# A change to a kernel

A Trainium2 kernel in raw Bass. Each change is traced through the code before it is run; then its result is given, and at the end why.

## The inputs

The reference program's inputs, by name, type and shape:

~~~text
x: float32 [3125, 128]
src: int32 [53125]
dst: int32 [53125]
edge_attr_32: float32 [53125, 32]
L0_gnn_W: float32 [128, 128]
L0_gnn_att: float32 [256]
L0_gnn_bias: float32 [128]
L1_gnn_Wq: float32 [128, 128]
L1_gnn_bq: float32 [128]
L1_gnn_Wk: float32 [128, 128]
L1_gnn_bk: float32 [128]
L1_gnn_Wv: float32 [128, 128]
L1_gnn_bv: float32 [128]
L1_gnn_We: float32 [32, 8]
L1_gnn_be: float32 [8]
L1_gnn_Wo: float32 [128, 128]
L1_gnn_bo: float32 [128]
L1_gnn_gamma: float32 [128]
L1_gnn_beta: float32 [128]
~~~

## The kernel

This version passes the check below. Parts that the changes do not touch are left out, as marked.

~~~python
from contextlib import ExitStack
import concourse.bass as bass
from concourse import mybir
F32 = mybir.dt.float32
BF16 = mybir.dt.bfloat16
I32 = mybir.dt.int32
ALU = mybir.AluOpType
ACT = mybir.ActivationFunctionType
AX = mybir.AxisListType
NODES, EDGES, F, ED, H = 3125, 53125, 128, 32, 8
DH = F // H
P = 128
BN = 125
BLOCKS = NODES // BN
TILES = -(-EDGES // P)
FULL = EDGES // P
REST = EDGES - FULL * P
GV = P // H
GROUPS = -(-(TILES + BLOCKS - 1) // GV)
VISITS = GROUPS * GV
# ... lines 21 to 25 left out
QV = 4
VP = 112
VK = VISITS // VP
GK = VP // GV
SLOT = DH + 2
W0 = F + H
W1 = 2 * F
ROW = 2 * P + 2
ATTR_C = 16
AG = -(-TILES // ATTR_C)
PAD_DST = 4000
BIG = float(2 ** 100)
LOW = -BIG
# ... lines 39 to 44 stand in the diff
def gnn_kernel(nc, x, src, dst, edge_attr, w0, att, bias0, wq, bq, wk, bk, wv, bv, we, be, wo, bo, gamma,
               beta, out):
    ctx = ExitStack()
    def sb(name, shape, dt=F32):
        return ctx.enter_context(nc.sbuf_tensor(name, shape, dt))
    def sem(name):
        return ctx.enter_context(nc.semaphore(name))
    def wait(eng, s, value):
        if not isinstance(value, int) or value > 0:
            if isinstance(s, Signal):
                eng.wait_ge(s.s, s.base + value)
            else:
                eng.wait_ge(s, value)
    with ctx:
        edge_rows = nc.dram_tensor("edge_rows", (TILES + 1, ROW), I32, kind="Internal").ap()
# ... lines 60 to 63 left out
        xs = sb("xs", [BN, BLOCKS, F])
        hn = sb("hn", [BN, BLOCKS, F])
        h0b = sb("h0b", [P, VISITS * H])
        h0 = h0b[0:BN, 0:BLOCKS * W0].rearrange("p (b f) -> p b f", f=W0)
        ebias = h0b[:, 0:VISITS * H].rearrange("p (v h) -> p v h", h=H)
        nd = sb("nd", [BN, BLOCKS, 2 * H])
        nd3 = sb("nd3", [BN, BLOCKS, 3, 2 * H], BF16)
        acc = sb("acc", [BN, BLOCKS, H * SLOT])
# ... lines 72 to 74 left out
        G = sb("G", [P, UNROLL, GV, W1])
# ... lines 76 to 79 left out
        work2 = G[0:BN, :, :, :].rearrange("p u v f -> p (u v f)")[:, BLOCKS * F:2 * BLOCKS * F].rearrange(
            "p (b f) -> p b f", f=F)
        bias_v = G[0:VP, :, :, :].rearrange("p u v f -> p (u v f)")[:, 8192:8192 + VK * P * H].rearrange(
            "p (k e h) -> p k e h", k=VK, h=H)
        rows_i = G[0:VP, :, :, :].rearrange("p u v f -> p (u v f)")[:, 0:VK * ROW].bitcast(I32).rearrange(
            "p (k r) -> p k r", k=VK)
        S = sb("S", [P, UNROLL, GV, BN])
        ST_ = sb("ST", [P, GV, P])
        ST = ST_[0:BN, :, :]
        ST_b = ST_[0:BN, :, :].rearrange("p v e -> p (v e)").bitcast(BF16)[:, 0:GV * P].rearrange("p (v e) -> p v e", v=GV)
        PV = sb("PV", [P, GV, H, SLOT])
# ... lines 91 to 95 left out
        def views(tensor, start, shapes):
            made, at = [], start
            for parts, shape, dt in shapes:
                size = 1
                for d in shape:
                    size *= d
                v = tensor[0:parts, at:at + size]
                if dt is not F32:
                    v = v.bitcast(dt)
                names = "abc"[:len(shape)]
                made.append(v.rearrange(f"p ({' '.join(names)}) -> p {' '.join(names)}", **dict(zip(names, shape)))
                            if len(shape) > 1 else v)
                at += size
# ... lines 109 to 117 stand in the diff
            (BN, (6, BLOCKS * H), F32), (VP, (VK, ROW), F32)))
        nst = nst_.rearrange("p k (b h) -> p k b h", h=H)
        pen = sb("pen", [P, GROUPS, P + 1], BF16)
        pcur = sb("pcur", [P, UNROLL, P + 1], BF16)
        idx_all = sb("idx_all", [P, VISITS + UNROLL * GV], I32)
        idx_stage = sb("idx_stage", [P, UNROLL, GV], I32)
# ... lines 124 to 144 left out
        attrT = sb("attrT", [P, QV * P])
        ident = sb("ident", [P, P])
        ones = sb("ones", [P, P])
# ... lines 148 to 156 stand in the diff
        Hsel = sb("Hsel", [P, H])
        E0 = sb("E0", [P, H])
        pad_i = sb("pad_i", [1, 2, P + 2], I32)
        FL = sb("FL", [TILES // QV, 2, QV])
        vstat = sb("vstat", [VP, 10, VK])
        tidx = sb("tidx", [VP, VK], I32)
        chain_b = sb("chain_b", [VP, 2, VK, H])
        w0n = sb("w0n", [F, F])
        attc = sb("attc", [P, 2])
        attblk = sb("attblk", [P, 2 * H])
        WA = sb("WA", [P, F + 2 * H])
        Wqkv = sb("Wqkv", [P, 3 * F])
        Wo = sb("Wo", [P, F])
        WeBD = sb("WeBD", [P, QV, H])
# ... lines 171 to 191 stand in the diff
        s_penfree = sem("pen_bank_free")
        s_idx0 = sem("first_indices")
        s_watt, s_wps, s_wc = sem("att_blocks"), sem("weights_products"), sem("weights_ready")
        s_tab = [sem("table0_out"), sem("table1_out")]
        s_ebout, s_ebin, s_ebt, s_ebe = sem("bias_rows_out"), sem("bias_rows_in"), sem("bias_transposed"), sem("bias_copied")
        s_ebfin = sem("bias_complete")
        s_out = sem("out_written")
        s_self, s_hp, s_kvb, s_hrelu, s_xbeta, s_norm, s_res = (sem(n) for n in (
# ... lines 200 to 206 stand in the diff
                         carry=GROUPS, u_done=GROUPS, hop2=GROUPS, cc_mul=GROUPS, cc_done=GROUPS, f_done=GROUPS,
                         m_done=GROUPS, dd_ready=2 * GROUPS, p_ready=GROUPS, ps_ready=GROUPS, pT=GROUPS, pcols=GROUPS,
                         pv_ready=QUARTERS, mm_done=SUMMED, acc_added=SUMMED, df=2 * GROUPS, r8_ready=GROUPS,
# ... lines 210 to 212 left out
        class Layer:
            def __init__(self, n):
                self.sem = {k: sem(f"{k}_{n}") for k in NODE_SEMS} | loop_sem
                self.base = {k: (n == 1) * v for k, v in LOOP_SEMS.items()}
            def __getitem__(self, k):
                return Signal(self.sem[k], self.base.get(k, 0))
        L = [Layer(0), Layer(1)]
# ... lines 220 to 223 left out
        NODE_SEMS = NODE_SEMS[:5]
# ... lines 225 to 245 left out
        def attr_done(q):
            return min(q + 1, AG) if isinstance(q, int) else q + 1
        def restages(g):
# ... lines 249 to 263 stand in the diff
                         dst[FULL * P - 1:EDGES].rearrange("(a c) -> a c", a=1)).then_inc(s_er, 16)
            sp.dma_start(edge_rows[0:1, P:P + 1], pad_i[0:1, 0, P:P + 1]).then_inc(s_er, 16)
            sp.dma_start(edge_rows[FULL:FULL + 1, REST:P], pad_i[0:1, 0, 0:P - REST]).then_inc(s_er, 16)
# ... lines 267 to 277 stand in the diff
                wait(sp, L[0]["feat_out"], n + 1)
                sp.dma_start(table0_v[:, b0:b0 + nb, :], h0[:, b0:b0 + nb, :]).then_inc(s_tab[0], 16)
            sp.wait_ge(s_tail, 32)
            sp.wait_ge(s_penfree, -(-GROUPS // 3))
            def step(g, u, i, new, mid, old):
                if not has_attr(g, new):
                    return
                wait(sp, a_T, g - UNROLL + 1)
                to = attr_in[:, u, :]
                for lo, hi in ((0, 112), (112, 127)):
                    sp.dma_start(to[lo:hi, :],
                                 bass.AP(tensor=edge_attr.tensor, offset=lo * TILES * ED + g * (ATTR_C * ED),
                                         ap=[[TILES * ED, hi - lo], [1, ATTR_C * ED]])).then_inc(s_attr[u], 16)
# ... lines 291 to 311 left out
        def _(pool):
            n = [0]
            Rep4 = Rep.rearrange("p r (v h) -> p r v h", h=H)
            def then(ins):
                n[0] += 1
                ins.then_inc(s_pool, 1)
                pool.wait_ge(s_pool, n[0])
            pool.memset(pad_i[0:1, 0, 0:P], 0).then_inc(s_pool, 1)
            pool.memset(pad_i[0:1, 0, P:P + 2], -1).then_inc(s_pool, 1)
            pool.memset(pad_i[0:1, 1, :], PAD_DST).then_inc(s_pool, 1)
            pool.memset(ones[:, :], 1.0).then_inc(s_pool, 1)
            n[0] = 4
            then(pool.memset(dst_nat, NODES - 1))
            pool.sem_inc(s_const, 1)
            pool.memset(ident[:, :], 0.0).then_inc(s_pool, 1)
            pool.memset(HselT[:, :, :], 0.0).then_inc(s_pool, 1)
            pool.memset(Rep, 0.0).then_inc(s_pool, 1)
            n[0] += 3
# ... lines 330 to 338 stand in the diff
                                    base=0, pattern=[[0, H]], channel_multiplier=1))
            pool.sem_inc(s_const, 1)
            then(pool.affine_select(out=HselT[:, :, :], in_=HselT[:, :, :], compare_op=ALU.not_equal, fill=1.0,
                                    base=0, pattern=[[0, GV], [-1, H]], channel_multiplier=1))
            then(pool.affine_select(out=Rep4, in_=Rep4, compare_op=ALU.not_equal, fill=1.0,
                                    base=0, pattern=[[-GV, GK], [-1, GV], [0, H]], channel_multiplier=1))
            for t, w, k in ((headmask, H, DH), (Vsel, GV, H)):
                then(pool.affine_select(out=t[:, :], in_=ones[:, 0:w], compare_op=ALU.is_ge, fill=0.0,
                                        base=0, pattern=[[-k, w]], channel_multiplier=1))
                then(pool.affine_select(out=t[:, :], in_=t[:, :], compare_op=ALU.is_ge, fill=0.0,
                                        base=k - 1, pattern=[[k, w]], channel_multiplier=-1))
            pool.sem_inc(s_const, 1)
            pool.wait_ge(s_er, 160)
            pool.wait_ge(s_tidx, 1)
# ... lines 353 to 358 stand in the diff
                    wait(pool, s["idx_staged"], g - (UNROLL - 1))
                    for j in range(new):
                        wait(pool, s["pv_ready"], 4 * (g - UNROLL) + j + 1)
                        pool.sem_inc(s_go, 1)
                        for v in range(QV * j, QV * j + QV):
                            pool.indirect_dma_start(
                                G[:, u, v, 0:w], None, table,
                                bass.IndirectOffsetOnAxis(ap=idx_stage[:, u, v:v + 1], axis=0)
# ... lines 367 to 370 left out
            gathers(0, table0, W0)
# ... lines 372 to 383 left out
            for b0, nb in CHUNKS:
                wait(pool, L[1]["kv_copied"], b0 + nb)
                pool.tensor_tensor(kv[:, b0:b0 + nb, :], kv[:, b0:b0 + nb, :],
                                   rowv[:, 2:4, :].rearrange("p k f -> p (k f)").unsqueeze(1).to_broadcast([BN, nb, 2 * F]),
                                   ALU.add).then_inc(s_kvb, 1)
            pool.wait_ge(s_tab[1], 16 * len(CHUNKS))
            pool.wait_ge(s_ebt, VK * H)
# ... lines 391 to 393 left out
            for n, (b0, nb) in enumerate(CHUNKS):
                b = slice(b0, b0 + nb)
                pool.wait_ge(s_norm, n + 1)
# ... lines 397 to 414 stand in the diff
            act.wait_ge(s_vte, 2)
            act.activation(idx_stage[:, :, :].rearrange("p u v -> p (u v)"), idx_all[:, 0:UNROLL * GV], ACT.Copy).then_inc(s_idx0, 1)
            act.wait_ge(s_vt, 3)
            for k, w in enumerate((H * SLOT, F, 3 * 2 * H)):
                act.activation(offs[k], ex[0][0:1, 0:VISITS], ACT.Copy, scale=float(w)).then_inc(s_vte, 1)
            act.wait_ge(s_vt, 4)
            for k in range(2):
                to = chain_pen[:, k, :].rearrange("p (g v) -> p g v", v=GV)
                act.activation(to[:, :, ::-1] if k else to, bank[4 + k][0:H, 0:VISITS].rearrange("p (g v) -> p g v", v=GV),
                               ACT.Copy, scale=BIG).then_inc(s_vte, 1)
            act.wait_ge(s_vt, 5)
            act.activation(first_lid[:, :], sm[0:H, 256:256 + GROUPS], ACT.Copy).then_inc(s_vte, 1)
            def deviations(s, c, source, scrap):
                wait(act, s["xc"], c + 1)
                b0, nb = CHUNKS[c]
                for b in range(b0, b0 + nb):
                    last = act.activation(scrap[:, b, :], source[:, b, :], ACT.Square, bias=st[:, 1, b:b + 1],
                                          accum_out=st[:, 2, b:b + 1])
                last.then_inc(s.sem["sq"], 1)
            def root(s, c):
                wait(act, s["var"], c + 1)
                b0, nb = CHUNKS[c]
                act.activation(st[:, 4, b0:b0 + nb], st[:, 3, b0:b0 + nb], ACT.Sqrt).then_inc(s.sem["std"], 1)
            def transposed(s, n, used, count, rectify=True):
                wait(act, s["hT_ps"], n + 1)
# ... lines 440 to 465 stand in the diff
                wait(act, s_penfree, c - 1)
                act.activation(prod[:, c % 2, 0:ng * (P + 2)], ms[c % 2][:, 0:ng * (P + 2)], ACT.Copy,
                               scale=BIG).then_inc(s_pene, 1)
            def layer(n):
                s = L[n]
                pen_f = pen[:, :, :].rearrange("p g e -> p (g e)")
                def evac(g, j):
                    wait(act, s["t_done"], 4 * g + j + 1)
                    wait(act, s["expanded"], 4 * (g - 1) + j + 1)
                    act.activation((ST if n else ST_b)[:, QV * j:QV * j + QV, :],
                                   tp[j % 2][0:BN, :].rearrange("p (v e) -> p v e", v=QV), ACT.Copy).then_inc(s.sem["st_ready"], 1)
# ... lines 477 to 540 left out
                        act.activation(kv[:, b, :], feat_bank(b)[0:BN, F:3 * F], ACT.Copy).then_inc(L[1].sem["kv_copied"], 1)
# ... lines 542 to 546 left out
            def msgs_transposed(n):
# ... lines 548 to 550 left out
                act.activation(HT[:, n % 2, 0:nb * BN], tp[n % 2][:, 0:nb * BN], ACT.Copy).then_inc(s_fTe, 1)
            msgs_transposed(0)
            msgs_transposed(1)
            for k in range(len(CHUNKS) + 1):
                if k + 2 < len(CHUNKS):
                    msgs_transposed(k + 2)
                if k < len(CHUNKS):
                    deviations(F_, k, hn, work3)
                if k:
                    root(F_, k - 1)
        @block.tensor
# ... lines 562 to 578 stand in the diff
                last = pe.transpose(tp[0][:, VP * k:VP * k + VP], rows_f[:, k, 0:P], iv)
            last.then_inc(s_vt, 1)
            pe.wait_ge(s_vlid, 1)
            for k in range(VK):
                last = pe.transpose(tp[1][:, VP * k:VP * k + VP], lid_v[:, k, :], iv)
            last.then_inc(s_vt, 1)
            for k in range(VK):
                last = pe.matmul(ex[0][0:1, VP * k:VP * k + VP], vstat[:, 5, k:k + 1], iv, start=True, stop=True)
            last.then_inc(s_vt, 1)
            for m in range(2):
                for k in range(VK):
                    last = pe.matmul(bank[4 + m][0:H, VP * k:VP * k + VP],
                                     chain_b[:, m, k, :], iv, start=True, stop=True)
# ... lines 592 to 614 stand in the diff
                wait(pe, s_pene, c - 1)
                for g in range(3 * c, min(3 * c + 3, GROUPS)):
                    last = pe.matmul(ms[c % 2][:, (g % 3) * (P + 2):(g % 3 + 1) * (P + 2)],
                                     Rep[:, g % GK, :], rows_f[:, g // GK, P:ROW],
                                     start=True, stop=True)
                last.then_inc(s_pent, 1)
            def layer(n):
# ... lines 622 to 624 left out
                def one_hot_T(g, u, j):
                    wait(pe, s["S_ready"], 4 * g + j + 1)
                    wait(pe, s["st_ready"], 4 * g + j - 1)
                    for k in range(QV):
                        last = pe.transpose(tp[j % 2][0:BN, k * P:k * P + P], S[:, u, QV * j + k, :], ident[:, :])
# ... lines 630 to 657 left out
                def step(g, u, i, new, mid, old):
# ... lines 659 to 717 left out
                    if n == 0 and has_attr(g, new):
                        pe.wait_ge(s_attr[u], 48 * (i + 1))
                        wait(pe, a_Te, g)
                        for k in range(QV):
                            last = pe.transpose(ex[1][:, k * P:k * P + P], attr_in[:, u, k * P:k * P + P], ident[:, :])
                        last.then_inc(a_T, 1)
                    if mid:
# ... lines 725 to 728 left out
                        pe.transpose(sT[:, 2 * P:3 * P], EP[:, 0, :], ident[:, :]).then_inc(s.sem["pT"], 1)
                        wait(pe, s["r8_ready"], q + 1)
                        wait(pe, s["ohf_ready"], q + 1)
                        pe.matmul(sm[0:BN, 128:128 + H], OHF[:, :], R8[:, :], start=True, stop=True).then_inc(s.sem["al_mm"], 1)
                    if 2 * old > 7:
                        sums(g, u, 7)
                    if n == 0 and has_attr(g, new):
                        wait(pe, a_Te, g + 1)
                        wait(pe, a_out, g)
                        wait(pe, s["al_ready"], g)
                        for k in range(QV):
                            last = pe.matmul(sm[:, 256 + 32 * k:256 + 32 * k + 32], attrT[:, k * P:k * P + P],
# ... lines 741 to 747 stand in the diff
            for n, (b0, nb) in enumerate(CHUNKS):
                transposes(L[1], n, b0, nb)
                wait(pe, L[1]["hT"], n + 1)
                for k in range(nb):
                    wait(pe, L[1]["feat_out"], m - FEAT_BANKS + 1)
                    pe.matmul(feat_bank(m)[0:BN, 0:3 * F], HT[:, n % 2, k * BN:k * BN + BN], Wqkv[:, :],
                              start=True, stop=True).then_inc(L[1].sem["feat_done"], 1)
                    m += 1
            wait(pe, L[1]["feat_out"], BLOCKS)
            pe.wait_ge(s_ebin, 16 * VK)
# ... lines 758 to 762 left out
            for n, (b0, nb) in enumerate(CHUNKS):
                pe.wait_ge(s_fin_on, n + 1)
                wait(pe, s_fTe, n - 1)
                for k in range(nb):
                    last = pe.transpose(tp[n % 2][:, k * BN:k * BN + BN], work2[:, b0 + k, :], ident[0:BN, 0:BN])
                last.then_inc(s_fT, 1)
                pe.wait_ge(s_fTe, n + 1)
                wait(pe, s_fh, n - 1)
                for k in range(nb):
                    last = pe.matmul(ex[n % 2][0:BN, k * F:k * F + F], HT[:, n % 2, k * BN:k * BN + BN], Wo[:, :],
                                     start=True, stop=True)
                last.then_inc(s_fo, 1)
        @block.vector
        def _(ve):
            n_v = [0]
            def then(ins):
                n_v[0] += 1
# ... lines 780 to 829 stand in the diff
                ve.tensor_scalar(st[:, 1, b], st[:, 0, b], -1.0 / F, None, op0=ALU.mult).then_inc(s.sem["xc"], 1)
            def variance(s, c):
                b = slice(CHUNKS[c][0], sum(CHUNKS[c]))
                wait(ve, s["sq"], c + 1)
                ve.tensor_scalar(st[:, 3, b], st[:, 2, b], 1.0 / F, 1e-5, op0=ALU.mult, op1=ALU.add).then_inc(s.sem["var"], 1)
            def normalise(s, c, source, to):
                b0, nb = CHUNKS[c]
                wait(ve, s["std"], c + 1)
                then(ve.reciprocal(st[:, 5, b0:b0 + nb], st[:, 4, b0:b0 + nb]))
                for b in range(b0, b0 + nb):
# ... lines 840 to 872 stand in the diff
            ve.scalar_tensor_tensor(nd[:, :, H:2 * H], nst[:, 0, :, :], SLOPE, nst[:, 0, :, :], op0=ALU.mult,
                                    op1=ALU.max).then_inc(s_v, 1)
            n_v[0] += 1
            ve.wait_ge(s_v, n_v[0])
            then(ve.tensor_copy(nd3[:, :, 0, :], nd[:, :, :]))
            then(ve.tensor_tensor(nd[:, :, :], nd[:, :, :], nd3[:, :, 0, :], ALU.subtract))
# ... lines 879 to 884 stand in the diff
                d = prod[:, c % 2, 0:ng * (P + 2)].rearrange("p (g e) -> p g e", g=ng)
                ve.tensor_tensor(pen[:, 3 * c:3 * c + ng, :], d[:, :, 0:P + 1], d[:, :, 1:P + 2], ALU.subtract).then_inc(s_penfree, 1)
            ve.wait_ge(s_penfree, -(-GROUPS // 3))
            ve.wait_ge(s_vte, 8)
            ve.wait_ge(s_bz, 16)
            then(ve.tensor_tensor(xs[:, :, :], xs[:, :, :], rowv[:, 0, :].unsqueeze(1).to_broadcast([BN, BLOCKS, F]), ALU.add))
            def layer(n):
                s = L[n]
                k = 2 - n
                acc_f = acc[:, :, :].rearrange("p b f -> p (b f)")
# ... lines 895 to 1157 left out
                        ve.tensor_tensor(q_sb[:, b, :], feat_bank(b)[0:BN, 0:F], rowv[:, 1, :], ALU.add).then_inc(L[1].sem["feat_out"], 1)
# ... lines 1159 to 1193 left out
_OUTS = [((3125, 128), 'float32')]
# ... lines 1195 to 1210 left out
    got = tuple(r.results[0][f"out_{i}_dram"] for i in range(len(_OUTS)))
    return got[0]
~~~

## The check

Each version is built for the chip and then run in the instruction-level simulator with its race detector on. The run must end, and the outputs must be finite and agree with the reference within bounds. A version can fail by a data race, a semaphore race, a deadlock, NaN or inf, wrong values, a read of memory that it has not written, or a refusal by the build. The simulator fills memory that was never written with NaN and refuses most reads of bytes that still belong to an earlier tile.

## Change 1, to the kernel above

~~~diff
--- before.py
+++ after.py
@@ -39,6 +39,9 @@
 SLOPE = 0.2
 CHUNKS = [(s, min(3, BLOCKS - s)) for s in range(0, BLOCKS, 3)]
 FEAT_BANKS = 4
+FAR = 10000.0
+ROWS_AT = 6
+X_PARTS = [(0, 1), (1, 3), (3, 6), (6, len(CHUNKS))]
 class Signal:
     def __init__(self, s, base):
         self.s, self.base = s, base
@@ -109,9 +112,9 @@
             return made
         S_flat = S[:, :, :, :].rearrange("p k v n -> p (k v n)")
         work3 = S_flat[0:BN, 0:BLOCKS * F].rearrange("p (b f) -> p b f", f=F)
-        dst_nat, ge, vend, vtmp, lid_v, FLB_, cmpb, iota_i = views(S_flat, 0, (
-            (TILES // QV, (QV * P,), I32), (BLOCKS - 1, (2, TILES), F32), (VP, (TILES,), F32), (VP, (2, TILES), F32),
-            (VP, (VK, P), F32), (TILES // QV, (2 * QV, BLOCKS - 1), F32), (VP, (VK, BLOCKS - 1), F32), (P, (P,), I32)))
+        dst_nat, before_, below, cuts, lid_v, cmpb, iota_i = views(S_flat, 0, (
+            (TILES // QV, (QV * P,), I32), (TILES // QV, (2 * (BLOCKS - 1), QV), F32), (TILES // QV, (2, BLOCKS - 1), F32),
+            (VP, (7, BLOCKS - 1), F32), (VP, (VK, P), F32), (VP, (3 * VK, BLOCKS - 1), F32), (P, (P,), I32)))
         HT, Rep = views(ST_[:, :, :].rearrange("p v e -> p (v e)"), 0, (
             (P, (2, 3 * BN), F32), (VP, (GK, GV * H), F32)))
         nst_, rows_f = views(PV[:, :, :, :].rearrange("p v h k -> p (v h k)"), 0, (
@@ -148,9 +151,8 @@
         iota_n = sb("iota_n", [P, P])
         thr_row = sb("thr_row", [P, BLOCKS - 1])
         thr_i = sb("thr_i", [P, BLOCKS - 1], I32)
-        thr_col = sb("thr_col", [P, 1])
         vcol = sb("vcol", [VP, VK])
-        vcol_i = sb("vcol_i", [VP, VK + 1], I32)
+        vcol_i = sb("vcol_i", [VP, VK], I32)
         headmask = sb("headmask", [P, H])
         Vsel = sb("Vsel", [P, GV])
         HselT = sb("HselT", [H, GV, H])
@@ -171,21 +173,25 @@
         rowv = sb("rowv", [BN, 7, F])
         be_r = sb("be_r", [P, H])
         st = sb("st", [BN, 6, BLOCKS])
+        halves = sb("halves", [BN, BLOCKS, 6])
+        mv = sb("mv", [BN, BLOCKS, 2])
+        eps = sb("eps", [BN, 2])
         bank = [ctx.enter_context(nc.psum_tensor(f"bank{i}", [P, 512], F32)) for i in range(8)]
         tp = bank[0:2]
         ex = bank[2:4]
         ms = bank[4:6]
         sT = bank[6]
         sm = bank[7]
-        s_dst, s_x, s_w, s_pad, s_er, s_bz = (sem(n) for n in (
-            "dst_in", "x_in", "weights_in", "pads_out", "edge_rows_out", "bias_pad_out"))
+        s_dst, s_w0, s_w, s_er, s_bz, s_acc0, s_eps = (sem(n) for n in (
+            "dst_in", "first_weights_in", "weights_in", "edge_rows_out", "bias_pad_out", "sums_cleared", "eps_set"))
+        s_x = [sem(f"x_in{k}") for k in range(len(X_PARTS))]
         s_tail = sem("attr_tail_out")
         s_attr = [sem(f"attr_in{k}") for k in range(UNROLL)]
         s_rows = sem("rows_in")
         s_const = sem("constants")
         s_pool = sem("pool_done")
         s_v = sem("vector_done")
-        s_fl, s_flT, s_ge, s_diff = sem("firsts_lasts"), sem("firsts_lasts_rows"), sem("block_steps"), sem("steps_summed")
+        s_fl, s_cuts = sem("tiles_below"), sem("tiles_below_summed")
         s_tidx, s_rowsf, s_vlid = sem("tile_index"), sem("rows_as_float"), sem("visit_ids")
         s_vt, s_vte = sem("visit_transposes"), sem("visit_copies")
         s_pent, s_pene = sem("pen_spread"), sem("pen_copied")
@@ -200,7 +206,8 @@
             "loop_sums", "loop_messages", "keys_values_complete", "h_rectified", "x_plus_beta",
             "normalised", "result"))
         s_go = sem("quarters_gathered")
-        NODE_SEMS = ("xc", "sq", "var", "std", "hn", "hT_ps", "hT", "feat", "feat_out", "feat_done", "kv_copied")
+        NODE_SEMS = ("xc", "sq", "var", "std", "hn", "hT_ps", "hT", "feat", "feat_out", "feat_done", "kv_copied",
+                     "halves", "inverse", "scales")
         LOOP_SEMS = dict(S_ready=QUARTERS, t_done=QUARTERS, st_ready=QUARTERS, expanded=QUARTERS, qk_done=0,
                          score_parts=GROUPS, scores_ready=GROUPS, es_ready=GROUPS, scoreT=GROUPS, esT_ready=GROUPS,
                          smax_ready=GROUPS, edge_scans=2 * GROUPS, rh_ready=GROUPS, hop1=GROUPS, x_done=GROUPS,
@@ -249,15 +256,20 @@
             return not (isinstance(g, int) and g + UNROLL >= GROUPS)
         @block.sync
         def _(sp):
+            x_v = x.rearrange("(b p) f -> p b f", p=BN)
+            def load_x(k):
+                b0, b1 = CHUNKS[X_PARTS[k][0]][0], sum(CHUNKS[X_PARTS[k][1] - 1])
+                sp.dma_start(xs[:, b0:b1, :], x_v[:, b0:b1, :]).then_inc(s_x[k], 16)
+            load_x(0)
+            load_x(1)
             sp.wait_ge(s_const, 1)
             a = 96 * QV * P
             sp.dma_start(dst_nat[0:96, :], dst[0:a].rearrange("(p c) -> p c", p=96)).then_inc(s_dst, 16)
             b = 103 * QV * P
             sp.dma_start(dst_nat[96:103, :], dst[a:b].rearrange("(p c) -> p c", c=QV * P)).then_inc(s_dst, 16)
             sp.dma_start(dst_nat[103:104, 0:EDGES - b], dst[b:EDGES].rearrange("(a c) -> a c", a=1)).then_inc(s_dst, 16)
-            sp.dma_start(edge_rows[0:FULL, 0:P], src[0:FULL * P].rearrange("(t c) -> t c", c=P)).then_inc(s_er, 16)
-            sp.dma_start(edge_rows[1:FULL, P:ROW],
-                         bass.AP(tensor=dst.tensor, offset=P - 1, ap=[[P, FULL - 1], [1, P + 2]])).then_inc(s_er, 16)
+            load_x(2)
+            load_x(3)
             sp.dma_start(edge_rows[0:1, P + 1:ROW], dst[0:P + 1].rearrange("(a c) -> a c", a=1)).then_inc(s_er, 16)
             sp.dma_start(edge_rows[FULL:FULL + 1, 0:REST], src[FULL * P:EDGES].rearrange("(a c) -> a c", a=1)).then_inc(s_er, 16)
             sp.dma_start(edge_rows[FULL:FULL + 1, P:P + 1 + REST],
@@ -267,11 +279,19 @@
             sp.dma_start(edge_rows[FULL + 1:FULL + 2, 0:P], pad_i[0:1, 0, 0:P]).then_inc(s_er, 16)
             sp.dma_start(edge_rows[FULL:FULL + 1, P + 1 + REST:ROW], pad_i[0:1, 1, 0:P + 1 - REST]).then_inc(s_er, 16)
             sp.dma_start(edge_rows[FULL + 1:FULL + 2, P:ROW], pad_i[0:1, 1, :]).then_inc(s_er, 16)
-            sp.dma_start(xs[:, :, :], x.rearrange("(b p) f -> p b f", p=BN)).then_inc(s_x, 16)
+            for k, w in enumerate((wq, wk, wv)):
+                sp.dma_start(Wqkv[:, F * k:F * k + F], w).then_inc(s_w, 16)
+            sp.dma_start(Wo[:, :], wo).then_inc(s_w, 16)
+            sp.wait_ge(s_v, 1)
+            for c in range(QV):
+                sp.dma_start(WeBD[ED * c:ED * c + ED, c, :], we).then_inc(s_w, 16)
+            for k, b in enumerate((bias0, bq, bk, bv, bo, gamma, beta)):
+                sp.dma_start(rowv[:, k, :], b.rearrange("(a f) -> a f", a=1).to_broadcast([BN, F])).then_inc(s_w, 16)
+            sp.dma_start(be_r[:, :], be.rearrange("(a f) -> a f", a=1).to_broadcast([P, H])).then_inc(s_w, 16)
             m = EDGES - 127 * TILES
             sp.dma_start(attr_tail[0:m, :], edge_attr[127 * TILES:EDGES, :]).then_inc(s_tail, 16)
             sp.dma_start(attr_tail[m:AG * ATTR_C, :], ones[0:AG * ATTR_C - m, 0:ED]).then_inc(s_tail, 16)
-            sp.wait_ge(s_v, 5)
+            sp.wait_ge(s_acc0, 1)
             sp.dma_start(bias_rows[TILES:TILES + 1, :], acc[0:1, :, :].rearrange("p b f -> p (b f)")[:, 0:P * H]).then_inc(s_bz, 16)
             table0_v = table0.rearrange("(b p) f -> p b f", p=BN)
             for n, (b0, nb) in enumerate(CHUNKS):
@@ -330,9 +350,8 @@
             then(pool.memset(E0[:, :], 0.0))
             pool.iota(iota_i[:, :], pattern=[[1, P]], base=0, channel_multiplier=0).then_inc(s_pool, 1)
             pool.iota(thr_i[:, :], pattern=[[BN, BLOCKS - 1]], base=BN, channel_multiplier=0).then_inc(s_pool, 1)
-            pool.iota(vcol_i[:, 0:VK], pattern=[[VP, VK]], base=0, channel_multiplier=1).then_inc(s_pool, 1)
-            pool.iota(vcol_i[:, VK:VK + 1], pattern=[[0, 1]], base=BN, channel_multiplier=BN).then_inc(s_pool, 1)
-            n[0] += 4
+            pool.iota(vcol_i[:, :], pattern=[[VP, VK]], base=0, channel_multiplier=1).then_inc(s_pool, 1)
+            n[0] += 3
             then(pool.affine_select(out=ident[:, :], in_=ident[:, :], compare_op=ALU.not_equal, fill=1.0,
                                     base=0, pattern=[[-1, P]], channel_multiplier=1))
             then(pool.affine_select(out=E0[:, :], in_=E0[:, :], compare_op=ALU.not_equal, fill=1.0,
@@ -353,6 +372,7 @@
             for k in range(VK):
                 pool.indirect_dma_start(rows_i[:, k, :], None, edge_rows,
                                         bass.IndirectOffsetOnAxis(ap=tidx[:, k:k + 1], axis=0)).then_inc(s_rows, 16)
+            pool.memset(acc[:, :, :], 0.0).then_inc(s_acc0, 1)
             def gathers(n, table, w):
                 s = L[n]
                 def step(g, u, i, new, mid, old):
@@ -397,18 +417,40 @@
                 pool.tensor_tensor(work[:, b, :], work[:, b, :], xs[:, b, :], ALU.add).then_inc(s_res, 1)
         @block.scalar
         def _(act):
-            act.dma_start(w0n[:, :], w0).then_inc(s_w, 16)
+            act.dma_start(w0n[:, :], w0).then_inc(s_w0, 16)
             for k in range(2):
-                act.dma_start(attc[:, k:k + 1], att.rearrange("(t p a) -> t p a", p=P, a=1)[k]).then_inc(s_w, 16)
-            for k, w in enumerate((wq, wk, wv)):
-                act.dma_start(Wqkv[:, F * k:F * k + F], w).then_inc(s_w, 16)
-            act.dma_start(Wo[:, :], wo).then_inc(s_w, 16)
-            act.wait_ge(s_v, 5)
-            for c in range(QV):
-                act.dma_start(WeBD[ED * c:ED * c + ED, c, :], we).then_inc(s_w, 16)
-            for k, b in enumerate((bias0, bq, bk, bv, bo, gamma, beta)):
-                act.dma_start(rowv[:, k, :], b.rearrange("(a f) -> a f", a=1).to_broadcast([BN, F])).then_inc(s_w, 16)
-            act.dma_start(be_r[:, :], be.rearrange("(a f) -> a f", a=1).to_broadcast([P, H])).then_inc(s_w, 16)
+                act.dma_start(attc[:, k:k + 1], att.rearrange("(t p a) -> t p a", p=P, a=1)[k]).then_inc(s_w0, 16)
+            act.dma_start(edge_rows[0:FULL, 0:P], src[0:FULL * P].rearrange("(t c) -> t c", c=P)).then_inc(s_er, 16)
+            act.dma_start(edge_rows[1:FULL, P:ROW],
+                          bass.AP(tensor=dst.tensor, offset=P - 1, ap=[[P, FULL - 1], [1, P + 2]])).then_inc(s_er, 16)
+            act.wait_ge(s_eps, 1)
+            act.activation(eps[:, 1:2], eps[:, 0:1], ACT.Sqrt)
+            act.wait_ge(s_wps, 2)
+            act.activation(WA[:, 0:F], sm[:, 0:F], ACT.Copy).then_inc(s_wc, 1)
+            act.activation(WA[:, F:F + 2 * H], sm[:, F:F + 2 * H], ACT.Copy).then_inc(s_wc, 1)
+            def spread(c):
+                wait(act, L[0]["xc"], c + 1)
+                b0, nb = CHUNKS[c]
+                act.activation(st[:, 4, b0:b0 + nb], mv[:, b0:b0 + nb, 1], ACT.Sqrt, bias=eps[:, 0:1]).then_inc(L[0].sem["std"], 1)
+            def rectified(c):
+                wait(act, L[0]["scales"], c + 1)
+                b0, nb = CHUNKS[c]
+                for b in range(b0, b0 + nb):
+                    last = act.activation(hn[:, b, :], xs[:, b, :], ACT.Relu, bias=st[:, 1, b:b + 1], scale=st[:, 5, b:b + 1])
+                last.then_inc(L[0].sem["hn"], 1)
+            def features0(n):
+                b0, nb = CHUNKS[n]
+                wait(act, L[0]["feat"], n + 1)
+                got = ex[n % 2][0:BN, 0:nb * (F + 2 * H)].rearrange("p (b f) -> p b f", b=nb)
+                act.activation(h0[:, b0:b0 + nb, :], got[:, :, 0:W0], ACT.Copy).then_inc(L[0].sem["feat_out"], 1)
+                act.activation(nd[:, b0:b0 + nb, 0:H], got[:, :, W0:W0 + H], ACT.Copy).then_inc(L[0].sem["feat_done"], 1)
+            for k in range(len(CHUNKS) + 3):
+                if k < len(CHUNKS):
+                    spread(k)
+                if 0 <= k - 1 < len(CHUNKS):
+                    rectified(k - 1)
+                if 0 <= k - 3:
+                    features0(k - 3)
             act.wait_ge(s_vt, 2)
             act.activation(idx_all[:, 0:VISITS], tp[0][:, 0:VISITS], ACT.Copy).then_inc(s_vte, 1)
             act.activation(lid[:, :], tp[1][:, 0:VISITS], ACT.Copy).then_inc(s_vte, 1)
@@ -440,26 +482,6 @@
                 wait(act, used, count)
                 nb = CHUNKS[n][1]
                 act.activation(HT[:, n % 2, 0:nb * BN], tp[n % 2][:, 0:nb * BN], ACT.Relu if rectify else ACT.Copy).then_inc(s.sem["hT"], 1)
-            def features0(n):
-                b0, nb = CHUNKS[n]
-                if n == 0:
-                    wait(act, s_wc, 2)
-                wait(act, L[0]["feat"], n + 1)
-                got = ex[n % 2][0:BN, 0:nb * (F + 2 * H)].rearrange("p (b f) -> p b f", b=nb)
-                act.activation(h0[:, b0:b0 + nb, :], got[:, :, 0:W0], ACT.Copy).then_inc(L[0].sem["feat_out"], 1)
-                act.activation(nd[:, b0:b0 + nb, 0:H], got[:, :, W0:W0 + H], ACT.Copy).then_inc(L[0].sem["feat_done"], 1)
-            act.wait_ge(s_wps, 2)
-            act.activation(WA[:, 0:F], sm[:, 0:F], ACT.Copy).then_inc(s_wc, 1)
-            act.activation(WA[:, F:F + 2 * H], sm[:, F:F + 2 * H], ACT.Copy).then_inc(s_wc, 1)
-            for k in range(len(CHUNKS) + 3):
-                if k < len(CHUNKS):
-                    deviations(L[0], k, xs, work2)
-                if 0 <= k - 1 < len(CHUNKS):
-                    root(L[0], k - 1)
-                if 0 <= k - 2 < len(CHUNKS):
-                    transposed(L[0], k - 2, L[0]["feat"], k - 3)
-                if 0 <= k - 3:
-                    features0(k - 3)
             for c in range(-(-GROUPS // 3)):
                 ng = min(3, GROUPS - 3 * c)
                 act.wait_ge(s_pent, c + 1)
@@ -562,17 +584,34 @@
         def _(pe):
             regs = [pe.alloc_register(f"pe_off{k}") for k in range(GV)]
             t4 = TILES // QV
-            pe.wait_ge(s_const, 2)
             pe.wait_ge(s_fl, 1)
-            for w in range(2):
-                for k in range(QV):
-                    last = pe.matmul(bank[w][0:BLOCKS - 1, k:TILES:QV], FLB_[:, w * QV + k, :], ident[0:t4, 0:t4], start=True, stop=True)
-            last.then_inc(s_flT, 1)
-            pe.wait_ge(s_ge, 1)
-            pe.matmul(bank[2][0:VP, 0:TILES], ones[0:BLOCKS - 1, 0:VP], ge[:, 1, :], start=True, stop=True).then_inc(s_diff, 1)
+            pe.matmul(bank[2][0:VP, 0:2 * (BLOCKS - 1)], ones[0:t4, 0:VP], below[:, :, :].rearrange("p w b -> p (w b)"),
+                      start=True, stop=True).then_inc(s_cuts, 1)
             pe.wait_ge(s_watt, 1)
             pe.transpose(sm[:, 0:F], w0n[:, :], ident[:, :]).then_inc(s_wps, 1)
             pe.matmul(sm[:, F:F + 2 * H], w0n[:, :], attblk[:, :], start=True, stop=True).then_inc(s_wps, 1)
+            def transposes(s, n, b0, nb):
+                wait(pe, s["hn"], n + 1)
+                wait(pe, s["hT"], n - 1)
+                for k in range(nb):
+                    last = pe.transpose(tp[n % 2][:, k * BN:k * BN + BN], hn[:, b0 + k, :], ident[0:BN, 0:BN])
+                last.then_inc(s.sem["hT_ps"], 1)
+            wait(pe, s_wc, 2)
+            def features(n):
+                wait(pe, L[0]["hT"], n + 1)
+                wait(pe, L[0]["feat_out"], n - 1)
+                wait(pe, L[0]["feat_done"], n - 1)
+                for k in range(CHUNKS[n][1]):
+                    last = pe.matmul(ex[n % 2][0:BN, k * (F + 2 * H):(k + 1) * (F + 2 * H)], HT[:, n % 2, k * BN:k * BN + BN],
+                                     WA[:, :], start=True, stop=True)
+                last.then_inc(L[0].sem["feat"], 1)
+            for n, (b0, nb) in enumerate(CHUNKS):
+                transposes(L[0], n, b0, nb)
+                if n:
+                    features(n - 1)
+            features(len(CHUNKS) - 1)
+            wait(pe, L[0]["feat_done"], len(CHUNKS))
+            wait(pe, L[0]["hT"], len(CHUNKS))
             pe.wait_ge(s_rowsf, 1)
             iv = ident[0:VP, 0:VP]
             for k in range(VK):
@@ -592,23 +631,6 @@
             last.then_inc(s_vt, 1)
             pe.wait_ge(s_vte, 2)
             pe.matmul(sm[0:H, 256:256 + GROUPS], E0[:, :], lid[:, 0:VISITS:GV], start=True, stop=True).then_inc(s_vt, 1)
-            def transposes(s, n, b0, nb):
-                wait(pe, s["hn"], n + 1)
-                wait(pe, s["hT"], n - 1)
-                for k in range(nb):
-                    last = pe.transpose(tp[n % 2][:, k * BN:k * BN + BN], hn[:, b0 + k, :], ident[0:BN, 0:BN])
-                last.then_inc(s.sem["hT_ps"], 1)
-            pe.wait_ge(s_vte, 5)
-            wait(pe, s_wc, 2)
-            for n, (b0, nb) in enumerate(CHUNKS):
-                transposes(L[0], n, b0, nb)
-                wait(pe, L[0]["hT"], n + 1)
-                wait(pe, L[0]["feat_out"], n - 1)
-                wait(pe, L[0]["feat_done"], n - 1)
-                for k in range(nb):
-                    last = pe.matmul(ex[n % 2][0:BN, k * (F + 2 * H):(k + 1) * (F + 2 * H)], HT[:, n % 2, k * BN:k * BN + BN],
-                                     WA[:, :], start=True, stop=True)
-                last.then_inc(L[0].sem["feat"], 1)
             pe.wait_ge(s_const, 3)
             pe.wait_ge(s_vte, 7)
             for c in range(-(-GROUPS // 3)):
@@ -741,7 +763,7 @@
                                              WeBD[:, :, :].rearrange("p c h -> p (c h)"), start=True, stop=True)
                         last.then_inc(a_mm, 1)
                 run_groups(pe, step)
-            pe.wait_ge(s_w, 19 * 16)
+            pe.wait_ge(s_w, 16 * 16)
             wait(pe, L[0]["feat_done"], len(CHUNKS) + 1)
             layer(0)
             m = 0
@@ -780,50 +802,116 @@
                 ins.then_inc(s_v, 1)
                 ve.wait_ge(s_v, n_v[0])
             regs = [ve.alloc_register(f"ve_off{k}") for k in range(GV)]
-            then(ve.memset(WeBD[:, :, :], 0.0))
+            ve.memset(WeBD[:, :, :], 0.0).then_inc(s_v, 1)
             ve.memset(idx_all[:, VISITS:], 0).then_inc(s_v, 1)
             ve.memset(D[:, :, :, :], LOW).then_inc(s_v, 1)
-            ve.memset(PV[:, :, :, :], 0.0).then_inc(s_v, 1)
             n_v[0] += 3
-            then(ve.memset(acc[:, :, :], 0.0))
+            ve.memset(eps[:, :], 1e-5).then_inc(s_eps, 1)
+            nb_ = BLOCKS - 1
+            t4 = TILES // QV
             ve.wait_ge(s_const, 2)
-            ve.tensor_copy(iota_n[:, :], iota_i[:, :]).then_inc(s_v, 1)
             ve.tensor_copy(thr_row[:, :], thr_i[:, :]).then_inc(s_v, 1)
-            ve.tensor_copy(vcol[:, :], vcol_i[:, 0:VK]).then_inc(s_v, 1)
-            n_v[0] += 3
-            then(ve.tensor_copy(thr_col[0:BLOCKS - 1, :], vcol_i[0:BLOCKS - 1, VK:VK + 1]))
+            n_v[0] += 1
+            then(ve.tensor_copy(vcol[:, :], vcol_i[:, :]))
             ve.wait_ge(s_dst, 48)
             then(ve.tensor_copy(FL[:, :, :], dst_nat[:, :].rearrange("p (k c) -> p c k", k=QV)[:, ::P - 1, :]))
-            t4 = TILES // QV
-            ve.tensor_copy(FLB_,
-                           FL[:, :, :].rearrange("p w k -> p (w k)").unsqueeze(2).to_broadcast([t4, 2 * QV, BLOCKS - 1])
-                           ).then_inc(s_fl, 1)
-            ve.wait_ge(s_flT, 1)
-            then(ve.tensor_scalar(ge[:, 0, :], bank[1][0:BLOCKS - 1, 0:TILES], thr_col[0:BLOCKS - 1, :], None, op0=ALU.is_ge))
-            ve.scalar_tensor_tensor(ge[:, 1, :], bank[0][0:BLOCKS - 1, 0:TILES], thr_col[0:BLOCKS - 1, :], ge[:, 0, :],
-                                    op0=ALU.is_lt, op1=ALU.mult).then_inc(s_ge, 1)
-            ve.memset(vtmp[:, 0, :], 1.0).then_inc(s_v, 1)
-            n_v[0] += 1
+            then(ve.tensor_tensor(before_.rearrange("p (w b) k -> p w b k", w=2),
+                                  FL[:, :, :].unsqueeze(2).to_broadcast([t4, 2, nb_, QV]),
+                                  thr_row[0:t4, :].unsqueeze(1).unsqueeze(3).to_broadcast([t4, 2, nb_, QV]), ALU.is_lt))
+            ve.tensor_reduce(below.rearrange("p w b -> p (w b)"), before_, AX.X, ALU.add).then_inc(s_fl, 1)
+            ve.tensor_scalar(vstat[:, 0, :], vcol[:, :], FAR, None, op0=ALU.subtract).then_inc(s_v, 1)
+            ve.memset(cuts[:, 6, :], 0.0).then_inc(s_v, 1)
+            ve.tensor_copy(iota_n[:, :], iota_i[:, :]).then_inc(s_v, 1)
+            n_v[0] += 3
             ve.wait_ge(s_v, n_v[0])
-            ve.wait_ge(s_diff, 1)
-            then(ve.tensor_tensor_scan(vend[:, :], vtmp[:, 0, :], bank[2][0:VP, 0:TILES], 0.0, ALU.add, ALU.add))
-            for k in range(VK):
-                then(ve.scalar_tensor_tensor(vtmp[:, 1, :], vend[:, :], vcol[:, k:k + 1], vend[:, :], op0=ALU.is_le, op1=ALU.mult))
-                ve.tensor_reduce(vstat[:, 1, k:k + 1], vtmp[:, 1, :], AX.X, ALU.max).then_inc(s_v, 1)
-                n_v[0] += 1
-                then(ve.tensor_scalar(vtmp[:, 0, :], vend[:, :], vcol[:, k:k + 1], None, op0=ALU.is_le))
-                then(ve.tensor_reduce(vstat[:, 0, k:k + 1], vtmp[:, 0, :], AX.X, ALU.add))
-            ve.tensor_copy(tidx[:, :], vstat[:, 0, :]).then_inc(s_tidx, 1)
-            ve.wait_ge(s_w, 19 * 16)
+            first_in, last_in, inside, rank, visit, tile = (cuts[:, k, :] for k in range(6))
+            ve.wait_ge(s_cuts, 1)
+            then(ve.tensor_copy(cuts[:, 0:2, :].rearrange("p w b -> p (w b)"), bank[2][0:VP, 0:2 * nb_]))
+            then(ve.tensor_tensor(inside, first_in, last_in, ALU.subtract))
+            then(ve.tensor_tensor_scan(rank, cuts[:, 6, :], inside, 0.0, ALU.add, ALU.add))
+            then(ve.scalar_tensor_tensor(tile, inside, -FAR, last_in, op0=ALU.mult, op1=ALU.add))
+            then(ve.tensor_tensor(visit, tile, rank, ALU.add))
+            def visits_by_cut(to, limit, cut, op):
+                then(ve.tensor_tensor(cmpb[:, VK * to:VK * to + VK, :], cut.unsqueeze(1).to_broadcast([VP, VK, nb_]),
+                                      limit.unsqueeze(2).to_broadcast([VP, VK, nb_]), op))
+            visits_by_cut(0, vstat[:, 0, :], visit, ALU.is_le)
+            then(ve.tensor_reduce(vstat[:, 1, :], cmpb[:, 0:VK, :], AX.X, ALU.add))
+            then(ve.tensor_tensor(vstat[:, 2, :], vcol[:, :], vstat[:, 1, :], ALU.subtract))
+            ve.tensor_scalar(tidx[:, :], vstat[:, 2, :], float(TILES), None, op0=ALU.min).then_inc(s_tidx, 1)
+            ve.wait_ge(s_w0, 48)
             ve.wait_ge(s_const, 3)
             for k in range(2):
                 ve.tensor_scalar(attblk[:, k * H:k * H + H], headmask[:, :], attc[:, k:k + 1], None, op0=ALU.mult).then_inc(s_v, 1)
             n_v[0] += 2
             ve.wait_ge(s_v, n_v[0])
             ve.sem_inc(s_watt, 1)
-            then(ve.tensor_reduce(Hsel[:, :], ident[:, :].rearrange("p (v h) -> p h v", h=H), AX.X, ALU.add))
-            then(ve.tensor_scalar(Wqkv[:, 0:F], Wqkv[:, 0:F], DH ** -0.5, None, op0=ALU.mult))
-            then(ve.tensor_scalar(rowv[:, 1, :], rowv[:, 1, :], DH ** -0.5, None, op0=ALU.mult))
+            def halves_of(c):
+                for k, (c0, c1) in enumerate(X_PARTS):
+                    if c == c0:
+                        ve.wait_ge(s_x[k], 16)
+                b0, nb = CHUNKS[c]
+                for b in range(b0, b0 + nb):
+                    last = ve.bn_stats(halves[:, b, :], xs[:, b, :])
+                last.then_inc(L[0].sem["halves"], 1)
+            def moments(c):
+                wait(ve, L[0]["halves"], c + 1)
+                b0, nb = CHUNKS[c]
+                for b in range(b0, b0 + nb):
+                    last = ve.bn_aggr(mv[:, b, :], halves[:, b, :])
+                last.then_inc(L[0].sem["xc"], 1)
+            def inverses(c):
+                wait(ve, L[0]["std"], c + 1)
+                b0, nb = CHUNKS[c]
+                ve.reciprocal(st[:, 5, b0:b0 + nb], st[:, 4, b0:b0 + nb]).then_inc(L[0].sem["inverse"], 1)
+            def shifts(c):
+                wait(ve, L[0]["inverse"], c + 1)
+                b0, nb = CHUNKS[c]
+                ve.scalar_tensor_tensor(st[:, 1, b0:b0 + nb], mv[:, b0:b0 + nb, 0], -1.0, st[:, 5, b0:b0 + nb],
+                                        op0=ALU.mult, op1=ALU.mult).then_inc(L[0].sem["scales"], 1)
+            def transposed0(n):
+                wait(ve, L[0]["hT_ps"], n + 1)
+                wait(ve, L[0]["feat"], n - 1)
+                nb = CHUNKS[n][1]
+                ve.tensor_copy(HT[:, n % 2, 0:nb * BN], tp[n % 2][:, 0:nb * BN]).then_inc(L[0].sem["hT"], 1)
+            def visit_blocks():
+                then(ve.tensor_scalar(vstat[:, 3, :], vstat[:, 2, :], float(TILES), None, op0=ALU.min))
+                then(ve.tensor_scalar(vstat[:, 4, :], vstat[:, 3, :], FAR, None, op0=ALU.subtract))
+                visits_by_cut(1, vstat[:, 3, :], first_in, ALU.is_le)
+                visits_by_cut(2, vstat[:, 4, :], tile, ALU.is_lt)
+                ve.tensor_reduce(vstat[:, 5, :], cmpb[:, VK:2 * VK, :], AX.X, ALU.add).then_inc(s_v, 1)
+                ve.tensor_reduce(vstat[:, 6, :], cmpb[:, 2 * VK:3 * VK, :], AX.X, ALU.add).then_inc(s_v, 1)
+                n_v[0] += 2
+                then(ve.tensor_tensor(vstat[:, 1, :], vstat[:, 1, :], vstat[:, 5, :], ALU.add))
+                then(ve.tensor_tensor(vstat[:, 1, :], vstat[:, 1, :], vstat[:, 6, :], ALU.subtract))
+                then(ve.tensor_scalar(vstat[:, 5, :], vstat[:, 1, :], float(BLOCKS - 1), None, op0=ALU.min))
+                then(ve.tensor_scalar(vstat[:, 6, :], vstat[:, 5, :], float(BN), None, op0=ALU.mult))
+            def visit_rows():
+                ve.wait_ge(s_rows, 16 * VK)
+                ve.tensor_copy(rows_f[:, :, :], rows_i[:, :, :]).then_inc(s_rowsf, 1)
+                ve.wait_ge(s_rowsf, 1)
+                ve.tensor_tensor(vstat[:, 7, :], rows_f[:, :, P], rows_f[:, :, 2 * P], ALU.subtract).then_inc(s_v, 1)
+                ve.tensor_tensor(vstat[:, 8, :], rows_f[:, :, P + 1], rows_f[:, :, 2 * P + 1], ALU.subtract).then_inc(s_v, 1)
+                n_v[0] += 2
+                then(ve.tensor_tensor(lid_v[:, :, :], rows_f[:, :, P + 1:2 * P + 1],
+                                      vstat[:, 6, :].unsqueeze(2).to_broadcast([VP, VK, P]), ALU.subtract))
+                then(ve.tensor_copy(chain_b[:, :, :, :].rearrange("p m k h -> p (m k) h"),
+                                    vstat[:, 7:9, :].rearrange("p m k -> p (m k)").unsqueeze(2).to_broadcast([VP, 2 * VK, H])))
+                ve.sem_inc(s_vlid, 1)
+            for k in range(len(CHUNKS) + 2):
+                if k < len(CHUNKS):
+                    halves_of(k)
+                if 0 <= k - 1 < len(CHUNKS):
+                    inverses(k - 1)
+                if k < len(CHUNKS):
+                    moments(k)
+                if 0 <= k - 1 < len(CHUNKS):
+                    shifts(k - 1)
+                if 0 <= k - 2:
+                    transposed0(k - 2)
+                if k == 2:
+                    visit_blocks()
+                if k == ROWS_AT:
+                    visit_rows()
             def sums_of(s, c, source):
                 b = slice(CHUNKS[c][0], sum(CHUNKS[c]))
                 then(ve.tensor_reduce(st[:, 0, b], source[:, b, :], AX.X, ALU.add))
@@ -840,33 +928,6 @@
                     last = ve.tensor_scalar(to[:, b, :], source[:, b, :], st[:, 1, b:b + 1], st[:, 5, b:b + 1],
                                             op0=ALU.add, op1=ALU.mult)
                 last.then_inc(s.sem["hn"], 1)
-            ve.wait_ge(s_rows, 16 * VK)
-            ve.tensor_copy(rows_f[:, :, :], rows_i[:, :, :]).then_inc(s_rowsf, 1)
-            ve.wait_ge(s_rowsf, 1)
-            then(ve.tensor_tensor(cmpb[:, :, :], rows_f[:, :, P + 1:P + 2].to_broadcast([VP, VK, BLOCKS - 1]),
-                                  thr_row[0:VP, :].unsqueeze(1).to_broadcast([VP, VK, BLOCKS - 1]), ALU.is_ge))
-            then(ve.tensor_reduce(vstat[:, 2, :], cmpb[:, :, :], AX.X, ALU.add))
-            then(ve.tensor_tensor(vstat[:, 3, :], vcol[:, :], vstat[:, 1, :], ALU.subtract))
-            then(ve.tensor_tensor(vstat[:, 4, :], vstat[:, 3, :], vstat[:, 2, :], ALU.add))
-            then(ve.tensor_scalar(vstat[:, 5, :], vstat[:, 4, :], float(BLOCKS - 1), None, op0=ALU.min))
-            then(ve.tensor_scalar(vstat[:, 6, :], vstat[:, 5, :], float(BN), None, op0=ALU.mult))
-            then(ve.tensor_tensor(vstat[:, 7, :], rows_f[:, :, P], rows_f[:, :, 2 * P], ALU.subtract))
-            then(ve.tensor_tensor(vstat[:, 8, :], rows_f[:, :, P + 1], rows_f[:, :, 2 * P + 1], ALU.subtract))
-            ve.tensor_copy(chain_b[:, :, :, :].rearrange("p m k h -> p (m k) h"),
-                           vstat[:, 7:9, :].rearrange("p m k -> p (m k)").unsqueeze(2).to_broadcast([VP, 2 * VK, H])
-                           ).then_inc(s_v, 1)
-            n_v[0] += 1
-            then(ve.tensor_tensor(lid_v[:, :, :], rows_f[:, :, P + 1:2 * P + 1],
-                                  vstat[:, 6, :].unsqueeze(2).to_broadcast([VP, VK, P]), ALU.subtract))
-            ve.sem_inc(s_vlid, 1)
-            ve.wait_ge(s_x, 16)
-            for k in range(len(CHUNKS) + 2):
-                if k < len(CHUNKS):
-                    sums_of(L[0], k, xs)
-                if 0 <= k - 1 < len(CHUNKS):
-                    variance(L[0], k - 1)
-                if 0 <= k - 2:
-                    normalise(L[0], k - 2, xs, hn)
             wait(ve, L[0]["feat_out"], len(CHUNKS))
             wait(ve, L[0]["feat_done"], len(CHUNKS))
             then(ve.tensor_tensor(nst[:, 0, :, :], h0[:, :, F:W0], nd[:, :, 0:H], ALU.add))
@@ -879,6 +940,11 @@
             then(ve.tensor_copy(nd3[:, :, 1, :], nd[:, :, :]))
             then(ve.tensor_tensor(nd[:, :, :], nd[:, :, :], nd3[:, :, 1, :], ALU.subtract))
             ve.tensor_copy(nd3[:, :, 2, :], nd[:, :, :]).then_inc(L[0].sem["feat_done"], 1)
+            ve.wait_ge(s_w, 16 * 16)
+            ve.tensor_reduce(Hsel[:, :], ident[:, :].rearrange("p (v h) -> p h v", h=H), AX.X, ALU.add).then_inc(s_v, 1)
+            ve.tensor_scalar(Wqkv[:, 0:F], Wqkv[:, 0:F], DH ** -0.5, None, op0=ALU.mult).then_inc(s_v, 1)
+            n_v[0] += 2
+            then(ve.tensor_scalar(rowv[:, 1, :], rowv[:, 1, :], DH ** -0.5, None, op0=ALU.mult))
             for c in range(-(-GROUPS // 3)):
                 ng = min(3, GROUPS - 3 * c)
                 ve.wait_ge(s_pene, c + 1)
~~~

### Trace

1. Hunks in order.
- New constants `FAR`, `ROWS_AT = 6`, `X_PARTS`; `CHUNKS` has 9 entries, the last `(24, 1)`.
- `S_flat` views become `dst_nat`, `before_`, `below`, `cuts`, `lid_v`, `cmpb`, `iota_i`.
- `thr_col` goes; `vcol_i` shrinks; `halves`, `mv`, `eps` are new.
- Semaphores: `s_w0`, `s_acc0`, `s_eps`, four `s_x`, `s_fl`, `s_cuts`, three node names per layer.
- Sync: `x` in four parts; two `edge_rows` DMAs leave; 16 weight DMAs arrive; the `bias_rows` DMA waits on `s_acc0`.
- Pool: one iota fewer; the `acc` memset arrives.
- Scalar: `w0n`, `attc` on `s_w0`; two `edge_rows` DMAs; layer-0 normalisation moves before the visit copies.
- Tensor: `pe.wait_ge(s_const, 2)` and `pe.wait_ge(s_vte, 5)` go; one `bank[2]` matmul; layer-0 features move forward.
- Vector: the `PV` and `acc` memsets go; new visit arithmetic; `bn_stats`, `bn_aggr`; `Hsel` and the scalings move late.

2. DMA counts. `s_er`: two DMAs on scalar, eight on sync, 160, as pool waits. `s_w`: 3+1+4+7+1 = 16 DMAs, 256 = `16 * 16`. `s_w0`: three DMAs, 48. `X_PARTS` covers blocks 0-2, 3-8, 9-17 and 18-24, and `halves_of` waits at c = 0, 1, 3, 6. All four counts match.

3. `S_flat` layout. TILES = 416, t4 = 104, GROUPS = 28, VISITS = 448, VK = 4. Offsets in words: `dst_nat` 0-512, `before_` 512-704, `below` 704-752, `cuts` 752-920, `lid_v` 920-1432, `cmpb` 1432-1720, `iota_i` 1720-1848. The views are disjoint, and one buffer of `S` holds 16·125 = 2000 words.

4. Is `sp.wait_ge(s_v, 1)` met by one increment only? The `WeBD` memset lost its `then`, so three memsets increment `s_v` with no wait between them. All three increments ride on vector instructions, and the Trainium skill ("PSUM — Partial Sum Buffer") states that this queue is strict FIFO and that an attached increment fires on completion. The value 1 belongs to the `WeBD` memset. How the checker labels a wait on an intermediate value is not printed; a small risk of C remains.

5. Removed waits on tensor. Without `s_const >= 2`, `ones` is still ordered: `s_fl` follows `ve.wait_ge(s_const, 2)`, and pool waited for its first five memsets before the first `sem_inc`. `ident` is read after `s_watt`, which vector raises after `s_const >= 3`. `s_vte >= 5` kept the feature matmuls off `tp` and `ex[0]` until the visit copies; the order is now reversed, and `wait(pe, L[0]["feat_done"], 9)` and `hT >= 9` stand before the visit transposes. Vector's read of `bank[2]` precedes `features(0)` through `s_watt`.

6. Can the new pipeline deadlock? Vector at k: `halves_of(k)`, `inverses(k-1)` needing `std >= k`, `moments(k)`, `shifts(k-1)`, `transposed0(k-2)` needing `hT_ps >= k-1` and `feat >= k-3`. Scalar at k: `spread(k)` needing `xc >= k+1`, `rectified(k-1)`, `features0(k-3)` needing `feat >= k-2`. At k = 3, scalar needs `feat >= 1`: tensor needs `hn >= 2` (scalar k = 2), then `hT >= 1` (vector k = 2). At k = 6, `transposed0(4)` needs `feat >= 3`; `features(2)` needs `feat_out >= 1` from scalar k = 3. At the end, `transposed0(8)` at k = 10 feeds `features(8)` and `features0(8)` at scalar k = 11. `visit_rows` needs `s_rows`, which needs `s_tidx`, raised before the loop. No cycle forms.

7. Do `rows_i` and `rows_f` collide with the moved stage? `rows_i` lies in `G` words 0-1032, which `work` (lines 76 to 79 left out) may share; `deviations(L[0], ...)` into `work2` is removed. `rows_f` lies in `PV` after `nst_`, at 1200-2232 of 2304. `HT` is written by vector after `feat >= n-1`, the reader of the same slot. `tp[n % 2]` is rewritten after `hT >= n-1`.

8. The removed `ve.memset(PV[:, :, :, :], 0.0)`. Who writes `PV` now before the layer? `nst_` covers partitions 0-124, words 0-1200; `rows_f` covers partitions 0-111, words 1200-2232. Words 200-1200 (of `nst` only `nst[:, 0]` is written), partitions 125-127, partitions 112-127 above word 1200, and words 2232-2304 stay unwritten until the layer. SLOT = 18 = DH + 2: sixteen message columns, and two more. Whether the layer writes both extra columns before `sums` reads `PV` lies in lines that are left out. No printed line writes `PV` in the layer, so this is a possible G that cannot be settled. The old memset was overwritten by row and statistic values over part of `PV`, so it could not have supplied needed zeros there; elsewhere it supplied written bytes.

9. The `acc` memset on pool. The `bias_rows` DMA waits on `s_acc0`. Vector's later use of `acc` is ordered through `s_bz >= 16`, which follows that DMA.

10. Neighbours on scalar. `act.activation(eps[:, 1:2], eps[:, 0:1], ACT.Sqrt)` overwrites a column that vector's memset wrote, after `s_eps >= 1`; nothing reads column 1. `rectified` reads `st[:, 5]` and `st[:, 1]` after `scales`; `shifts` itself waited on `inverse`. `xs` reaches scalar through vector's `s_x` wait. Relu(x·inv − mean·inv) equals the old rectified result if `mv[..., 1]` is the population variance.

11. Neighbours on vector. `cuts[:, 6, :]` and `vstat[:, 0, :]` are covered by `ve.wait_ge(s_v, n_v[0])`. `tidx` is written as int32 from `vstat[:, 2, :]`, which `then` closed. In `visit_blocks`:
`ve.tensor_reduce(vstat[:, 5, :], cmpb[:, VK:2 * VK, :], ...).then_inc(s_v, 1)`, the same for `vstat[:, 6, :]`, `n_v[0] += 2`, then `then(ve.tensor_tensor(vstat[:, 1, :], vstat[:, 1, :], vstat[:, 5, :], ALU.add))`.
`then` counts, attaches the increment and waits after the instruction is issued. So the add, which reads `vstat[:, 5, :]`, is issued with no wait on the reduce that writes it. Is this closed? The Trainium skill ("VectorE: DVE Perf Modes") says the drain does not make a same-engine read-after-write safe, and that a semaphore or one intervening op removed the stale read in its measurement. One op intervenes here, so the chip probably reads the right value, but no semaphore orders the pair. The passing code put `ve.wait_ge(s_v, n_v[0])` before such reads (after the `nd[:, :, H:2 * H]` write). The detector should see an unordered write and read of SBUF at k = 2, on every schedule.

12. Remaining places. In `visit_rows` the `lid_v` op reads `rows_f` and `vstat[:, 6, :]`, both waited on; its `then` waits for the total, so `chain_b` reads `vstat[:, 7:9, :]` safely. The late `Wqkv` scaling follows `s_w >= 256`, and the `rowv` `then` covers `Hsel`. Visit arithmetic: `inside` is 1 where boundary b cuts tile `last_in`; the extra visit is `last_in + rank`, shifted by −FAR to exclude uncut boundaries; tile = min(v − count, 416), within the 417 rows. The Trainium skill does not say what shapes `bn_stats` accepts; a refusal is possible, not shown.

13. Weighing. A refusal of `bn_stats` or of the 4-D broadcasts would come first but has no printed support. The `s_v >= 1` wait closes in step 4. The unwaited read of `vstat[:, 5, :]` in `visit_blocks` is present on every schedule and comes well before any read of `PV` in layer 0, which is only possible. The doubt is whether the detector counts a same-engine pair with one op between. The forecast is a data race on `vstat[:, 5, :]`.

Verdict before the run: it fails with a data race (chance of passing: 24 in 100).

### Result

The version failed with a data race.

~~~text
RaceCondition: Single-core race (core 0)
READ(vstat) without proper synchronization with prior op WRITE(vstat) which is DVE instruction #51, but this READ is only synchronized with DVE instructions through #50.
Prior Instruction I-9506 : DVE TensorReduce wait:S[vector_done]>=24 out=[dt.float32@vstat_set+20:[[40, 112], [1, 4]]] in=[dt.float32@S_set+1528:[[6000, 112], [24, 4], [1, 24]]] op=AluOpType.add axis=AxisListType.X  update:S[vector_done]++1
Current Instruction I-9508 : DVE TensorTensor out=[dt.float32@vstat_set+4:[[40, 112], [1, 4]]] in=[dt.float32@vstat_set+4:[[40, 112], [1, 4]], dt.float32@vstat_set+20:[[40, 112], [1, 4]]] op=AluOpType.add  update:S[vector_done]++1
~~~

## Why change 1 failed

Another version passed the same check. Against the failing version:

~~~diff
--- before.py
+++ after.py
@@ -879,8 +879,8 @@
                 visits_by_cut(1, vstat[:, 3, :], first_in, ALU.is_le)
                 visits_by_cut(2, vstat[:, 4, :], tile, ALU.is_lt)
                 ve.tensor_reduce(vstat[:, 5, :], cmpb[:, VK:2 * VK, :], AX.X, ALU.add).then_inc(s_v, 1)
-                ve.tensor_reduce(vstat[:, 6, :], cmpb[:, 2 * VK:3 * VK, :], AX.X, ALU.add).then_inc(s_v, 1)
-                n_v[0] += 2
+                n_v[0] += 1
+                then(ve.tensor_reduce(vstat[:, 6, :], cmpb[:, 2 * VK:3 * VK, :], AX.X, ALU.add))
                 then(ve.tensor_tensor(vstat[:, 1, :], vstat[:, 1, :], vstat[:, 5, :], ALU.add))
                 then(ve.tensor_tensor(vstat[:, 1, :], vstat[:, 1, :], vstat[:, 6, :], ALU.subtract))
                 then(ve.tensor_scalar(vstat[:, 5, :], vstat[:, 1, :], float(BLOCKS - 1), None, op0=ALU.min))
~~~

The fault is in the new `visit_blocks`. `ve.tensor_reduce(vstat[:, 5, :], ...)` and the reduce into `vstat[:, 6, :]` only increment `s_v`, and `n_v[0] += 2` only counts. `then` attaches its increment and issues `ve.wait_ge(s_v, n_v[0])` after its own instruction, so the add `vstat[:, 1, :] + vstat[:, 5, :]` goes out with no wait on either reduce. The message names this pair. I-9506 writes `vstat_set+20` (5·VK = 20) from `S_set+1528` (1432 + 4·24), and I-9508 reads `+20` with no wait.

The deciding rule comes from the message: a DVE read must be synchronized with the DVE write, here #51, and this read was synchronized only through #50. In the passing kernel, the reduce into `vstat[:, 2, :]` stood inside `then`, so its reader came after a wait. The repair counts one increment and puts the second reduce inside `then`. The wait for both increments then precedes the add, which is a real semaphore order and a cure.

The Trainium skill ("VectorE: DVE Perf Modes") measured stale same-engine reads between consecutive ops and found that one intervening DVE op removed them. Here the second reduce intervenes, so skill and message differ: the checker objects, while the chip would likely read the right value (not run). The same page notes that the compiler still requires a semaphore.

The trace in hindsight. Step 11 decided it, naming the pair that the message reports, and the message's offset 1528 agrees with step 3's `cmpb` start at 1432. The result settles step 13's doubt: the detector counts a same-engine pair with one op between. The passing version differs only in `visit_blocks`. It therefore keeps the wait `sp.wait_ge(s_v, 1)` (step 4), the removed `PV` memset (step 8) and `bn_stats` (step 12), and none of them fails the check; for the chip this settles nothing. Steps 7 and 8 rested on left-out lines. Step 10 stated the population variance in `mv` only as a condition, and no printed line settles it.

To carry over. When a change turns `then(...)` into a bare `.then_inc(s_v, 1)` with `n_v[0] +=`, check that a wait on `s_v` is issued before the next vector instruction that reads those results. A `then` around the reader waits only after the reader has been issued.
